# A change to a kernel

A Trainium2 kernel in raw Bass. Each change is traced through the code before it is run; then its result is given, and at the end why.

## The inputs

From the reference program:

~~~python
kernel_name = 'mk_seq_preln_d2_jaxref_r8_9b7748'
~~~

The reference program's inputs, by name, type and shape:

~~~text
L0_attn_x: float32 [1, 1024, 256]
L0_attn_Wq: float32 [256, 2048]
L0_attn_Wk: float32 [256, 2048]
L0_attn_Wv: float32 [256, 2048]
L0_attn_Wo: float32 [2048, 256]
L0_attn_betas: float32 [1, 16, 1, 128]
L0_ffn_gate_w: float32 [16, 256]
L0_ffn_w_gate_up: float32 [16, 256, 352]
L0_ffn_w_down: float32 [16, 176, 256]
L0_ffn_shared_gate_up: float32 [256, 704]
L0_ffn_shared_down: float32 [352, 256]
L1_attn_W_Q: float32 [256, 256]
L1_attn_W_K: float32 [256, 256]
L1_attn_W_V: float32 [256, 256]
L1_ffn_router_w: float32 [8, 256]
L1_ffn_gate_w: float32 [8, 176, 256]
L1_ffn_up_w: float32 [8, 176, 256]
L1_ffn_down_w: float32 [8, 256, 176]
~~~

## The kernel

This version passes the check below. Parts that the changes do not touch are left out, as marked.

~~~python
from contextlib import ExitStack
import concourse.bass as bass
from concourse import mybir
F32 = mybir.dt.float32
F32R = mybir.dt.float32r
BF16 = mybir.dt.bfloat16
I32 = mybir.dt.int32
ALU = mybir.AluOpType
ACT = mybir.ActivationFunctionType
AX = mybir.AxisListType
P = 128
T = 1024
# ... lines 13 to 15 left out
HALF = T // 2
TPH = NT // 2
EPS = 1e-5
H, DK, SEG = 16, 128, 64
NSEG = T // SEG
HQ = 4
NQ = H // HQ
GROUP = 2
# ... lines 24 to 44 left out
class Norm:
    def __init__(self, nc, ctx, x, ident):
        def sb(name, shape, dt=F32):
            return ctx.enter_context(nc.sbuf_tensor(name, shape, dt))
        def sem(name):
            return ctx.enter_context(nc.semaphore(name))
        self.x, self.ident = x, ident
# ... lines 52 to 63 left out
    def invert(self, pool, n, half):
        tiles = slice(half * TPH, (half + 1) * TPH)
        pool.wait_ge(self.var_eps_done, 2 * n + half + 1)
        pool.tensor_tensor(self.rstd[:, tiles], self.var_eps[:, tiles], self.power[:, tiles], ALU.pow)\
            .then_inc(self.rstd_done, 1)
    def statistics(self, dve, n, half, loaded=None):
        tiles = range(half * TPH, (half + 1) * TPH)
        for j in tiles:
            if loaded is not None and j % 2 == 0:
                dve.wait_ge(loaded[j // 2], 16)
            dve.bn_stats(out=self.stats[:, j, :], in_=self.x[:, j, :]).then_inc(self.stats_done, 1)
        for j in tiles:
# ... lines 76 to 78 left out
        at = slice(half * TPH, (half + 1) * TPH)
        dve.tensor_scalar(self.var_eps[:, at], self.mean_var[:, at, 1], EPS, None, ALU.add)\
# ... lines 81 to 86 left out
    def turn(self, pe, n, half, banks):
        for k in range(KD):
            b = KD * half + k
            pe.wait_ge(self.xn_done, NT * n + (half + 1) * TPH)
            for t in range(TPH):
                last = pe.transpose(banks[b][:, t * P:(t + 1) * P],
                                    self.xn[n][:, half * TPH + t, k * P:(k + 1) * P], self.ident[:, :])
# ... lines 94 to 109 left out
class Carried:
    def __init__(self, nc, ctx):
        def sem(name):
            return ctx.enter_context(nc.semaphore(name))
        self.space = ctx.enter_context(nc.sbuf_tensor("carried", [P, HQ, T], F32))
        flat = self.space[:, :, :].rearrange("p h t -> p (h t)")
        self.tiles = [flat[:, 3 * D * i:3 * D * (i + 1)].rearrange("p (i d) -> p i d", d=D) for i in range(2)]
# ... lines 117 to 126 left out
class SharedTiles:
# ... lines 128 to 139 left out
    def load_first(self, sp, carried):
        for q in range(2):
            self.load(sp, carried.tiles[q], q, carried.tile_loaded[q])
def busy(pe, bank, ident, count):
    for _ in range(count):
        pe.transpose(bank[:, 0:P], ident[:, :], ident[:, :])
# ... lines 146 to 150 left out
def delta_attention(nc, outer, norm, carried, x, ident, ident_ready, scratch, x_in, Wq, Wk, Wv, Wo, betas, mask_in,
                    place_in, next_tiles, signals):
    with ExitStack() as ctx:
        def sb(name, shape, dt=F32):
            return ctx.enter_context(nc.sbuf_tensor(name, shape, dt))
# ... lines 156 to 158 left out
        def bank(name):
            return ctx.enter_context(nc.psum_tensor(name, [P, HALF], F32))
# ... lines 161 to 171 left out
        mask = sb("mask", [P, SEG])
# ... lines 173 to 177 left out
        sqk = sb("sigma", [P, HQ, NT, 4, SEG])
        sk = [sb(f"sigma_k{i}", [P, HALF]) for i in range(2)]
# ... lines 180 to 185 left out
        dl = [[sb(f"minus_delta{g}{par}", [P, GROUP, MC]) for par in range(2)] for g in range(2)]
        sm = sb("scores", [P, NT, SEG])
# ... lines 188 to 222 left out
        STAGES, STEPS = 2 * NQ, NSEG // 2
        early = SEG - SEG // NQ
        AHEAD_AT = {u: [("project", u)] for u in range(7)}
        AHEAD_AT |= {7: [("project", 7), ("turn", 0)], 8: [("turn", 1), ("project", 8)],
                     9: [("turn", 2), ("project", 9)], 10: [("turn", 3), ("project", 10)], 11: [("project", 11)]}
        AT_START = [("project", u) for u in range(9)] + [
            ("turn", 0), ("project", 9), ("turn", 1), ("project", 10), ("turn", 2), ("project", 11), ("turn", 3)]
# ... lines 230 to 242 left out
        with nc.Block() as block:
            @block.sync
            def _(sp):
# ... lines 246 to 284 left out
                of_segment = scratch.rearrange("(b t par r) d -> b par r t d", b=2, t=TPH, par=2)
                for par in range(2):
                    sp.dma_start(y_in[1][par * SEG:par * SEG + early, :, :], of_segment[1, par, 0:early, :, :])\
# ... lines 288 to 295 left out
            def _(pool):
# ... lines 297 to 305 left out
                heads = [slice(h * DK, (h + 1) * DK) for h in range(HQ)]
                def split(i, n, start=None):
                    if start is not None:
# ... lines 309 to 321 left out
                def set_constants():
                    for g in range(2):
                        for par in range(2):
                            rows = slice(par * SEG, (par + 1) * SEG)
                            pool.wait_ge(consts_set, 3 + 2 * (2 * g + par))
                            pool.memset(dl[g][par][:, :, :], 0.0).then_inc(consts_set, 1)
                            pool.wait_ge(consts_set, 4 + 2 * (2 * g + par))
                            pool.memset(dl[g][par][rows, :, DK:MC], -1.0).then_inc(consts_set, 1)
                    pool.wait_ge(consts_set, 11)
                    pool.memset(probs[:, :, :], 0.0).then_inc(consts_set, 1)
                def shift_scores(n):
                    pool.wait_ge(max_ready, n + 1)
                    pool.tensor_tensor(sm[:, :, :], sm[:, :, :], mx[:, :].unsqueeze(2).to_broadcast([P, NT, SEG]),
                                       ALU.subtract).then_inc(shifted, 1)
                def probabilities(n, before=True):
# ... lines 337 to 339 left out
                    for par in range(2):
                        rows = slice(par * SEG, (par + 1) * SEG)
                        pool.tensor_tensor(probs[rows, :, par * SEG:(par + 1) * SEG], sm[rows, :, :],
                                           rs[rows, :].unsqueeze(2).to_broadcast([SEG, NT, SEG]), ALU.mult)\
# ... lines 344 to 380 left out
            def _(pe):
# ... lines 382 to 391 left out
                def project(n, half, u, free=None, at_start=None):
                    b = A[PROJECT_BANK[u]] if at_start is None else at_start
                    if free is not None:
                        pe.wait_ge(*free)
                    if u % 4 == 0:
                        pe.wait_ge(low_done, 3 * n + u // 4 + 1)
                    if at_start is not None:
                        pass
                    elif 2 <= u < 8:
                        pe.wait_ge(qk_copied, 8 * n + u - 1)
                    elif u == 8:
                        pe.wait_ge(skt_copied, 4 * n + 1)
                    elif u > 8:
                        pe.wait_ge(v_copied, 4 * n + u - 8)
                    for k in range(KD):
                        if u < 8:
                            i, h = u // 4, u % 4
                            cols = slice(half * HALF, (half + 1) * HALF)
                            last = split3(pe, b[:, :],
                                          (w_high[i][:, k, h * DK:(h + 1) * DK], w_low[i][:, k, h * DK:(h + 1) * DK]),
                                          (xh[:, k, cols], xl[:, k, cols]), k == 0, k == KD - 1)
                        else:
                            j = half * TPH + u - 8
                            last = split3(pe, b[:, :], (xh[:, k, j * P:(j + 1) * P], xl[:, k, j * P:(j + 1) * P]),
                                          (w_high[0][:, k, :], w_low[0][:, k, :]), k == 0, k == KD - 1)
                    last.then_inc(proj_ready, 1)
                def turn_sigma_k(n, half, h, at_start=None):
                    b = A[SIGMA_K_BANK[h]] if at_start is None else at_start
                    if at_start is not None:
# ... lines 421 to 426 left out
                    for t in range(TPH):
                        last = pe.transpose(b[:, t * P:(t + 1) * P], sk[h % 2][:, t * P:(t + 1) * P], ident[:, :])
                    last.then_inc(skt_ready, 1)
                def seed(g):
                    pe.matmul(MM[g][:, 0:GROUP * MC], ident[:, :], start[:, :], start=True, stop=True,
                              skip_group_check=True).then_inc(upd_ready[g], 1)
                def read_memory(it, g, s):
                    pair, par = s // 2, s % 2
                    pe.wait_ge(mem_copied[g], 16 * it + s + 1)
                    for hh in range(GROUP):
                        last = pe.matmul(KQ[g][:, hh * MC:(hh + 1) * MC],
                                         sqk[:, GROUP * g + hh, pair, 2 * par:2 * par + 2, :], mz[g][:, hh, :],
                                         start=True, stop=True)
                    last.then_inc(kq_ready[g], 1)
                def update_memory(it, g, s):
                    pair, par = s // 2, s % 2
                    pe.wait_ge(dl_ready[g], 15 * it + s + 1)
                    for hh in range(GROUP):
                        last = pe.matmul(MM[g][:, hh * MC:(hh + 1) * MC], skt[:, GROUP * g + hh, pair, :],
                                         dl[g][par][:, hh, :], start=False, stop=True, skip_group_check=True)
                    last.then_inc(upd_ready[g], 1)
                def scores(n, half, pp):
                    for s in range(STEPS):
                        for hh in range(GROUP):
                            h, pair, par = GROUP * pp + hh, s // 2, s % 2
                            seg = slice((half * STEPS + s) * SEG, (half * STEPS + s + 1) * SEG)
                            at = (hh * TPH + pair) * SEG
                            last = pe.matmul(L[0][par * SEG:(par + 1) * SEG, at:at + SEG], qT[:, h, seg], kT[:, h, seg],
                                             start=True, stop=True)
                    last.then_inc(sc_ready, 1)
                def turn_probs(n, pp, hh):
                    for t in range(TPH):
                        last = pe.transpose(L[hh][:, t * P:(t + 1) * P], probs[:, hh * TPH + t, :], ident[:, :])
# ... lines 460 to 467 left out
                def turn_reading(half, h):
                    for t in range(TPH):
                        last = pe.transpose(L[READINGS_BANK[h]][:, t * P:(t + 1) * P], read[:, half, h, t, :], ident[:, :])
# ... lines 471 to 477 left out
                def slot(it, half, m, first, last):
# ... lines 479 to 513 left out
                    if ahead:
                        for what, u in AHEAD_AT.get(m, ()):
# ... lines 516 to 523 left out
                            project(n + 1, 1 - half, u, free)
# ... lines 525 to 553 left out
                for i, (what, u) in enumerate(AT_START):
# ... lines 555 to 560 left out
                    else:
                        project(0, 0, u, None, norm_banks[i % 4])
                wait_copied("project", 11)
# ... lines 564 to 587 left out
            def _(act):
# ... lines 589 to 594 left out
                def copy_projection(n, half, u, at_start=None):
                    bank = A[PROJECT_BANK[u]] if at_start is None else at_start
# ... lines 597 to 605 left out
                def copy_sigma_k(n, half, h, at_start=None):
                    bank = A[SIGMA_K_BANK[h]] if at_start is None else at_start
# ... lines 608 to 615 left out
                def scale_reading(it, g, s):
                    half, pair, par = s // STEPS, s % STEPS // 2, s % 2
                    rows = slice(SEG, P) if par == 0 else slice(0, SEG)
# ... lines 619 to 641 left out
                def copy_ahead(it, half, m, last):
                    n = 2 * it + half
                    if not (last and half):
                        for what, u in AHEAD_AT.get(m - 1, ()):
                            (copy_sigma_k if what == "turn" else copy_projection)(n + 1, 1 - half, u)
                def slot(it, half, m, first, last):
                    n = 2 * it + half
                    if m == 0 and not first:
                        copy_out(n - 2, None)
                    if m in (4, 9):
                        exp_scores(n, m // 8)
                    if m in (9, 13):
                        copy_probs(n, (m - 9) // 4)
                    if m in (11, 15):
                        if m == 11 and not half:
                            act.wait_ge(beta_q_set, it + 1)
                        scale_local(n, half, (m - 11) // 4)
                def turn(it, first, last):
                    for half in range(2):
                        for at in range(STEPS):
                            s = half * STEPS + at
                            copy_ahead(it, half, 2 * at, last)
                            copy_memory(it, 1, s)
                            scale_reading(it, 0, s)
                            slot(it, half, 2 * at, first, last)
                            copy_ahead(it, half, 2 * at + 1, last)
                            if s < NSEG - 1:
                                copy_memory(it, 0, s + 1)
                            elif not last:
                                copy_memory(it, 0, NSEG)
                            scale_reading(it, 1, s)
                            slot(it, half, 2 * at + 1, first, last)
                for i, (what, u) in enumerate(AT_START):
                    (copy_sigma_k if what == "turn" else copy_projection)(0, 0, u, norm_banks[i % 4])
                copy_memory(0, 0, 0)
                all_turns(act, turn)
                copy_out(STAGES - 2)
                copy_out(STAGES - 1)
            @block.vector
            def _(dve):
                for half in range(2):
                    norm.statistics(dve, 0, half, x_loaded)
                for half in range(2):
                    norm.normalise(dve, 0, half)
                dve.wait_ge(high_done, 1)
                dve.tensor_tensor(w_low[0][:, :, :], w_staged[:, :, :], fr(w_high[0][:, :, :]), ALU.subtract)\
                   .then_inc(low_done, 1)
                for half in range(2):
                    norm.low(dve, 0, half, norm_banks)
                dve.wait_ge(beta_exp, 1)
                dve.tensor_scalar(beta_e[:, :], beta_e[:, :], 1.0, None, ALU.add).then_inc(beta_step, 1)
                dve.wait_ge(beta_step, 1)
# ... lines 694 to 701 stand in the diff
                    dve.tensor_scalar(e[u % 2][:, :], e[u % 2][:, :], 1.0, None, ALU.min).then_inc(exp_capped, 1)
                    dve.wait_ge(exp_capped, 8 * n + u + 1)
                    natural = (qT, kT)[i][:, h, half * HALF:(half + 1) * HALF]
                    if i:
                        if u >= 6:
                            dve.wait_ge(skt_ready, 4 * n + u - 5)
# ... lines 708 to 721 stand in the diff
                    rows = slice(par * SEG, (par + 1) * SEG)
                    dve.wait_ge(kq_ready[g], 16 * it + s + 1)
                    both = KQ[g][:, 0:GROUP * MC].rearrange("p (h c) -> p h c", h=GROUP)
                    dve.reciprocal(nr[g][:, :], both[:, :, DK]).then_inc(nr_ready[g], 1)
                    if s == NSEG - 1:
                        return
                    dve.wait_ge(nr_ready[g], 16 * it + s + 1)
                    for hh in range(GROUP):
                        h = GROUP * g + hh
                        last = dve.scalar_tensor_tensor(
                            out=dl[g][par][rows, hh, 0:DK], in0=KQ[g][rows, hh * MC:hh * MC + DK],
                            scalar=nr[g][rows, hh:hh + 1], in1=v[rows, pair, h * DK:(h + 1) * DK],
                            op0=ALU.mult, op1=ALU.subtract)
                    last.then_inc(dl_ready[g], 1)
                def mask_scores(n, before):
                    if before:
                        dve.wait_ge(p_ready, 2 * n)
                    dve.wait_ge(sc_ready, n + 1)
                    dve.scalar_tensor_tensor(
                        out=sm[:, :, :], in0=L[0][:, :].rearrange("p (a c) -> p a c", a=NT), scalar=SCORE_SCALE,
                        in1=mask[:, :].unsqueeze(1).to_broadcast([P, NT, SEG]), op0=ALU.mult, op1=ALU.add)\
                       .then_inc(masked, 1)
                    dve.wait_ge(masked, n + 1)
                    dve.tensor_reduce(mx[:, :], sm[:, :, :], AX.X, ALU.max).then_inc(max_ready, 1)
                def sum_exp(n):
                    dve.wait_ge(exp_ready, n + 1)
                    dve.tensor_reduce(ssum[:, :], sm[:, :, :], AX.X, ALU.add).then_inc(sum_ready, 1)
                    dve.wait_ge(sum_ready, n + 1)
                    dve.reciprocal(rs[:, :], ssum[:, :]).then_inc(inv_ready, 1)
                def add_reading(n, half, h):
                    dve.wait_ge(at_ready, 4 * n + h + 1)
                    src = L[READINGS_BANK[h]][:, :].rearrange("p (a b c) -> p a b c", b=2, c=SEG)
                    dst = att[:, half, h, :].rearrange("p (a b c) -> p a b c", b=2, c=SEG)
                    for par in range(2):
                        last = dve.scalar_tensor_tensor(
                            out=dst[:, :, par, :], in0=src[:, :, 1 - par, :], scalar=beta_q[:, h:h + 1],
                            in1=dst[:, :, par, :], op0=ALU.mult, op1=ALU.add)
                    last.then_inc(att_ready, 1)
                def set_beta(it):
                    dve.tensor_scalar(beta_q[:, :], beta[:, bass.ts(it, HQ)], 1.0, None, ALU.mult)
                    dve.tensor_scalar(one_less_q[:, :], one_less_beta[:, bass.ts(it, HQ)], 1.0, None, ALU.mult)\
                       .then_inc(beta_q_set, 1)
                def slot(it, half, m, first, last):
                    n = 2 * it + half
                    ahead, behind = not (last and half), not (first and not half)
                    if ahead:
                        for what, u in AHEAD_AT.get(m - 2, ()):
                            if what == "project" and u < 8:
                                sigma(n + 1, 1 - half, u)
                    if behind and m - 1 in READINGS_AT:
                        add_reading(n - 1, 1 - half, READINGS_AT[m - 1])
                    if m in (1, 7):
# ... lines 774 to 796 left out
                dve.tensor_tensor(x[:, 0:TPH, :], x[:, 0:TPH, :], y_in[0], ALU.add).then_inc(x_added, 1)
# ... lines 798 to 801 left out
                for par in range(2):
                    rows = slice(par * SEG, par * SEG + early)
                    dve.tensor_tensor(x[rows, TPH:NT, :], x[rows, TPH:NT, :], y_in[1][rows, :, :], ALU.add)\
# ... lines 805 to 807 left out
                for b in range(2):
                    dve.wait_ge(placed, b + 1)
                    at = slice(TPH + 2 * b, TPH + 2 * b + 2)
                    dve.tensor_tensor(x[:, at, :], x[:, at, :], L[b][:, :].rearrange("p (t d) -> p t d", d=D), ALU.add)
def sparse_layer(block, nc, outer, norm, carried, x, ident, ident_ready, tag, experts, picks, w, tiles=None, next_w=None,
                 out=None, signals=(), earlier_done=None):
    with ExitStack() as ctx:
        def sb(name, shape, dt=F32):
            return ctx.enter_context(nc.sbuf_tensor(f"{name}_{tag}", shape, dt))
        def sem(name):
            return outer.enter_context(nc.semaphore(f"{name}_{tag}"))
        def bank(name):
            return ctx.enter_context(nc.psum_tensor(f"{name}_{tag}", [P, HALF], F32))
        E, K, KT = experts, picks, picks * NT
        NB = blocks_of(E, K)
        shared = tiles is not None
        units = 2 * len(tiles.rows) if shared else 0
        N = 1 if shared else 3
        BEHIND = 4 if out is None else 0
        RING, ROW = (4, D) if out is None else (8, 2 * D)
        acc = [bank(f"down{i}") for i in range(4)]
        G, R, UP = bank("gate"), bank("routing"), [bank(f"up{i}") for i in range(2)]
        GU, XT, Y, HT = UP, (G, R), acc[0:2], acc[2:4]
        COUNTS = 2 * NT * E
        SLOTS = slice(COUNTS + (NT + 1) * E, COUNTS + (NT + 1) * E + 2 * NB)
        xh, xl = norm.xh, norm.xl
        rows = nc.dram_tensor(f"rows_{tag}", (T, ROW), F32).ap()
        if out is None:
# ... lines 836 to 839 left out
        consts = carried.next_table if out is not None else sb("consts", [P, table.shape[1]])
# ... lines 841 to 845 left out
        router = carried.next_router if out is not None else sb("router", [P, KD, E])
        if shared:
            stage = [*carried.tiles, sb("stage", [P, 3, D])]
# ... lines 849 to 864 left out
        before, begin = sb("before", [P, E, E]), sb("begin", [P, E])
# ... lines 866 to 868 left out
        slot_int, block_at = sb("slot_int", [P, KT], I32), sb("block_at", [P, KT])
# ... lines 870 to 882 left out
        if out is None:
# ... lines 884 to 888 left out
        if out is None:
# ... lines 890 to 915 left out
        def join(engine, half, k, part=range(TPH)):
# ... lines 917 to 919 left out
            for t in (half * TPH + i for i in part):
                engine.scalar_tensor_tensor(
                    out=x[:, t, :], in0=y[k][half][:, t - half * TPH, :], scalar=share[:, k, t:t + 1],
                    in1=x[:, t, :], op0=ALU.mult, op1=ALU.add).then_inc(joined, 1)
# ... lines 924 to 926 left out
        def _(sp):
            if out is None:
# ... lines 929 to 936 left out
            if shared:
                tiles.load(sp, stage[2], 2, stage_loaded)
# ... lines 939 to 946 left out
            if out is None:
# ... lines 948 to 955 left out
        def _(pool):
            if shared:
# ... lines 958 to 965 left out
                last = tiles.rows[2]
# ... lines 967 to 1000 left out
            def scatter(b):
                pool.wait_ge(y_copied, b + 1)
                to = bass.IndirectOffsetOnAxis(ap=scatter_at[:, b:b + 1], axis=0)
                if out is None:
# ... lines 1005 to 1010 left out
            pool.wait_ge(rows_stored, 32 if out is None else 64)
# ... lines 1012 to 1015 left out
            for b in range(NB):
                if b + RING < NB:
                    pool.wait_ge(xt_ready if out is None else y_copied, b + 1)
# ... lines 1019 to 1024 left out
        def _(pe):
            pe.wait_ge(ident_ready, 2)
            norm.turn(pe, N, 0, acc)
            def logits(half):
# ... lines 1029 to 1034 left out
                for t in range(half * TPH, (half + 1) * TPH):
                    tok = slice(t * P, (t + 1) * P)
# ... lines 1037 to 1049 left out
            def project(n, i):
                q, half = n // 2, n % 2
                count, cols = tiles.rows[q], slice(half * HALF, (half + 1) * HALF)
                if half == 0 and i == 0:
                    pe.wait_ge(split_done, q + 1)
                if i == 0 and n:
                    pe.wait_ge(silu_done, n)
                if i == 1 and n >= 2:
                    pe.wait_ge(h1_done, n - 1)
                for k in range(KD):
                    of = slice(k * P, k * P + count)
                    last = split3(pe, (G, UP[n % 2])[i][0:count, :], (w_high[q][:, i, of], w_low[q][:, i, of]),
                                  (xh[:, k, cols], xl[:, k, cols]), k == 0, k == KD - 1)
                last.then_inc((g_ready, u_ready)[i], 1)
            def gate_up(n):
                project(n, 0)
                project(n, 1)
            def down(n):
                q, half = n // 2, n % 2
                count = tiles.rows[q]
                pe.wait_ge(hl_done, n + 1)
                d = (w_high[q][0:count, 2, :], w_low[q][0:count, 2, :])
                for t in range(TPH):
                    tok = slice(t * P, (t + 1) * P)
                    last = split3(pe, acc[2 * half + t // 2][:, t % 2 * D:(t % 2 + 1) * D],
# ... lines 1075 to 1097 left out
            def number_shares():
                pe.wait_ge(share_done, 3)
                for i in range(NT):
                    for j in range(3):
                        last = pe.matmul(HT[1][:, 0:NB], in_slot[:, i, :], shares[:, i, j, :],
                                         start=i + j == 0, stop=i == NT - 1 and j == 2, skip_group_check=True)
                last.then_inc(shares_ready, 1)
            def turn_rows(b):
                pe.wait_ge(gathered[b % RING], 16 * (b // RING + 1))
                if b < 2:
                    pe.wait_ge(lists_ready, 1)
                else:
                    pe.wait_ge(xt_copied, b - 1)
                for k in range(KD):
                    last = pe.transpose(XT[b % 2][:, k * P:(k + 1) * P], xs[b % RING][:, k * P:(k + 1) * P],
                                        ident[:, :])
                last.then_inc(xt_ready, 1)
            def block_gate_up(b, first):
                pe.wait_ge(xt_copied, b + 1)
                if b >= 2:
                    pe.wait_ge(block_gated, b - 1)
                for k in range(KD):
                    last = pe.matmul(GU[b % 2][:, 0:2 * INTER], xT[b % 2][:, k, :],
                                     flat[:, bass.ds(first + k * 2 * INTER, 2 * INTER)],
                                     start=k == 0, stop=k == KD - 1)
                last.then_inc(gu_ready, 1)
            def turn_hidden(b):
                pe.wait_ge(block_gated, b + 1)
                if b >= 2:
                    pe.wait_ge(ht_copied, b - 1)
                for k in range(KD):
                    last = pe.transpose(HT[b % 2][:, k * P:(k + 1) * P], h[b % 2][:, k * P:(k + 1) * P], ident[:, :])
                last.then_inc(ht_ready, 1)
            def block_down(b, first):
                pe.wait_ge(ht_copied, b + 1)
                if b >= 2:
                    pe.wait_ge(y_copied, b - 1)
                for k, count in enumerate((P, INTER - P)):
                    last = pe.matmul(Y[b % 2][:, 0:D], hT[b % 2][0:count, k, :],
                                     flat[0:count, bass.ds(first + 4 * INTER + k * D, D)],
                                     start=k == 0, stop=k == 1)
                last.then_inc(y_ready, 1)
            if shared:
                norm.wait_split(pe, N, 0)
                project(0, 0)
                norm.turn(pe, N, 1, acc)
                project(0, 1)
                logits(0)
                logits(1)
                gate_up(1)
                down(0)
                count_tokens()
                gate_up(2)
                down(1)
                gate_up(3)
                down(2)
                gate_up(4)
                number_slots()
                down(3)
                gate_up(5)
                down(4)
# ... lines 1159 to 1174 stand in the diff
                down(5)
            pe.wait_ge(experts_ready, 1)
            firsts = {b: find_weights(b) for b in range(2)}
            pe.wait_ge(weights_loaded, 16 * E)
# ... lines 1179 to 1184 stand in the diff
                if shared and b == 1:
                    pe.wait_ge(added, 4)
                if 0 <= b - 1 < NB:
                    turn_hidden(b - 1)
                if b >= 2:
                    block_down(b - 2, firsts[b - 2])
        @block.scalar
        def _(act):
            def store_rows(half):
                act.wait_ge(norm.xn_done, NT * N + (half + 1) * TPH)
                act.dma_start(rows[half * HALF:(half + 1) * HALF, 0:D].rearrange("(t p) d -> p t d", p=P),
                              norm.xn[N][:, half * TPH:(half + 1) * TPH, :]).then_inc(rows_stored, 16)
            def silu(n):
                half, count = n % 2, tiles.rows[n // 2]
                act.wait_ge(g_ready, n + 1)
                act.activation(sg[half][0:count, :], G[0:count, :], ACT.Silu).then_inc(silu_done, 1)
            def high(n):
                half, count = n % 2, tiles.rows[n // 2]
                act.wait_ge(h1_done, n + 1)
                if n >= 2:
                    act.wait_ge(down_done, n - 1)
                act.activation(h_high[half][0:count, :], ht[half][0:count, :], ACT.Copy).then_inc(hh_done, 1)
            def copy_turned(half):
                for k in range(KD):
                    b = KD * half + k
                    act.wait_ge(norm.xT_done, 4 * N + b + 1)
                    act.activation(turned[:, k, half * HALF:(half + 1) * HALF], acc[b][:, :], ACT.Copy)\
                       .then_inc(turned_done, 1)
            if shared:
                act.wait_ge(carried.tile_loaded[0], 48)
                act.activation(w_high[0][:, :, :], stage[0][:, :, :], ACT.Copy).then_inc(high_done, 1)
                norm.high(act, N, 0, acc)
                store_rows(0)
                silu(0)
                norm.high(act, N, 1, acc)
                store_rows(1)
                high(0)
                for n in range(1, units):
                    silu(n)
                    high(n)
            else:
                store_rows(0)
                copy_turned(0)
                store_rows(1)
                copy_turned(1)
                act.wait_ge(to_exp, 1)
                act.activation(inverse[:, :], total[:, :], ACT.Exp).then_inc(exp_done, 1)
            def copy_rows(b):
                act.wait_ge(xt_ready, b + 1)
                if b >= 2:
                    act.wait_ge(gu_ready, b - 1)
                act.activation(xT[b % 2][:, :, :], XT[b % 2][:, 0:D].rearrange("p (k c) -> p k c", k=KD), ACT.Copy)\
# ... lines 1237 to 1249 left out
            for b in range(NB + 2):
# ... lines 1251 to 1254 left out
                if b >= 2 and out is None:
# ... lines 1256 to 1261 left out
        def _(dve):
# ... lines 1263 to 1276 left out
            def without_best():
                step(dve.scalar_tensor_tensor(out=s2[:, :, :], in0=best[:, 0, :, :], scalar=-LARGE, in1=s[:, :, :],
                                              op0=ALU.mult, op1=ALU.add))
            def copy_logits():
                dve.wait_ge(table_loaded, 16)
                dve.wait_ge(l_ready, 2)
                if shared:
                    both = R[:, 0:2 * NT * E].rearrange("p (t a e) -> p t a e", t=NT, a=2)
                    step(dve.tensor_copy(s[:, :, :], both[:, :, 0, :]))
                    step(dve.tensor_tensor(s[:, :, :], s[:, :, :], both[:, :, 1, :], ALU.add))
                else:
                    step(dve.tensor_copy(s[:, :, :], R[:, 0:NT * E].rearrange("p (t e) -> p t e", t=NT)))
            def first_slots():
# ... lines 1290 to 1292 left out
                step(dve.tensor_reduce(blocks_e[:, :], over[:, :, :], AX.X, ALU.add))
                step(dve.tensor_tensor(before[:, :, :], blocks_e[:, :].unsqueeze(1).to_broadcast([P, E, E]),
                                       const("earlier").rearrange("p (a b) -> p a b", b=E), ALU.mult))
                step(dve.tensor_reduce(begin[:, :], before[:, :, :], AX.X, ALU.add))
            def find_slot_shares():
                dve.wait_ge(exp_done, 1)
                step(dve.tensor_scalar(inverse[:, :], inverse[:, :], 1.0, None, ALU.add))
# ... lines 1300 to 1310 left out
            def find_slots():
                step(dve.tensor_tensor(place[:, :, :], R[:, COUNTS:COUNTS + NT * E].rearrange("p (t e) -> p t e", t=NT),
                                       begin[:, :].unsqueeze(1).to_broadcast([P, NT, E]), ALU.add))
# ... lines 1314 to 1316 left out
                step(dve.tensor_reduce(pos[:, :], picked[:, :, :, :].rearrange("p k t e -> p (k t) e"), AX.X, ALU.add))
                step(dve.tensor_copy(pos_int[:, :], pos[:, :]))
            def split_slots():
                step(dve.tensor_scalar(slot_int[:, :], pos_int[:, :], P - 1, None, ALU.bitwise_and))
                step(dve.tensor_tensor(block_at[:, :], pos[:, :], slot_int[:, :], ALU.subtract))
                step(dve.tensor_tensor(in_block[:, :, :], const("block").unsqueeze(1).to_broadcast([P, KT, NB]),
                                       block_at[:, :].unsqueeze(2).to_broadcast([P, KT, NB]), ALU.is_equal))
# ... lines 1324 to 1332 left out
            def write_lists():
                dve.wait_ge(numbered, 1)
                step(dve.tensor_copy(number[:, :], R[:, SLOTS]))
                step(dve.tensor_scalar(number[:, 0:NB], number[:, 0:NB], float(P), -float(P), ALU.mult, ALU.add))
                step(dve.tensor_tensor(gather_f[:, :], number[:, 0:NB], number[:, NB:2 * NB], ALU.add))
# ... lines 1338 to 1342 left out
                dve.tensor_tensor(scatter_at[:, :], gather_f[:, :], empty[:, :], ALU.add).then_inc(lists_ready, 1)
            def find_experts():
                step(dve.scalar_tensor_tensor(out=end[:, :], in0=blocks_e[:, :], scalar=float(P), in1=begin[:, :],
                                              op0=ALU.mult, op1=ALU.add))
                step(dve.tensor_scalar(ended[:, :], end[:, :], const("first"), None, ALU.is_le))
                step(dve.tensor_reduce(expert_f[:, :], ended[:, :], AX.X, ALU.add))
                dve.tensor_scalar(weight_at[:, :], expert_f[:, :], float(E - 1), float(WIDE), ALU.min, ALU.mult)\
                   .then_inc(experts_ready, 1)
            def hidden(n):
                half, count = n % 2, tiles.rows[n // 2]
                dve.wait_ge(u_ready, n + 1)
                dve.wait_ge(silu_done, n + 1)
                dve.tensor_tensor(ht[half][0:count, :], sg[half][0:count, :], UP[half][0:count, :], ALU.mult)\
                   .then_inc(h1_done, 1)
            def hidden_low(n):
                half, count = n % 2, tiles.rows[n // 2]
# ... lines 1359 to 1362 left out
            if shared:
                norm.low(dve, N, 0, acc)
            norm.normalise(dve, N, 1)
            if shared:
                norm.low(dve, N, 1, acc)
# ... lines 1368 to 1370 left out
            if shared:
# ... lines 1372 to 1375 left out
                dve.tensor_tensor(chosen[:, :, :], best[:, 0, :, :], best[:, 1, :, :], ALU.add)\
# ... lines 1377 to 1396 left out
                for half in range(2):
                    dve.wait_ge(down_done, units - 1 + half)
                    for b in (2 * half, 2 * half + 1):
                        dve.tensor_tensor(x[:, 2 * b:2 * b + 2, :], x[:, 2 * b:2 * b + 2, :],
                                          acc[b][:, :].rearrange("p (t d) -> p t d", t=2), ALU.add)\
# ... lines 1402 to 1429 left out
            def join_rows(b):
# ... lines 1431 to 1433 left out
                dve.scalar_tensor_tensor(out=ys[b % RING][:, :], in0=Y[b % 2][:, 0:D],
                                         scalar=slot_share[:, b:b + 1], in1=xs[b % RING][:, D:2 * D],
                                         op0=ALU.mult, op1=ALU.add).then_inc(y_copied, 1)
            for b in range(NB + 2):
# ... lines 1438 to 1441 left out
                if b >= 2 and out is not None:
                    join_rows(b - 2)
            def find_shares():
                dve.wait_ge(exp_done, 2)
                step(dve.tensor_reduce(total[:, :], s[:, :, :], AX.X, ALU.add))
# ... lines 1447 to 1464 left out
def retention(block, nc, outer, norm, carried, x, ident, ident_ready, tables, decay_in, join_last, read_back, next_w):
    with ExitStack() as ctx:
        def sb(name, shape, dt=F32):
            return ctx.enter_context(nc.sbuf_tensor(f"{name}_r", shape, dt))
        def sem(name):
            return outer.enter_context(nc.semaphore(f"{name}_r"))
# ... lines 1471 to 1490 left out
        units = [(0, 0), (1, 0), (0, 1), (1, 1)]
        unit_banks = [(B[4], B[5]), (B[6], B[7]), (B[0], B[1]), (B[2], B[3])]
        chunks = [(i, c, min(HALF, T - c)) for i in range(NT) for c in range(i * P, T, HALF)]
        chunks_to = [sum(1 for c in chunks if c[0] <= i) for i in range(NT)]
        @block.sync
        def _(sp):
            sp.wait_ge(read_back, 16 * K0)
            for i, t in enumerate(tables):
                sp.dma_start(cos_sin[:, i, :], t).then_inc(tables_loaded, 16)
            sp.dma_start(decay[:, :], decay_in).then_inc(decay_loaded, 16)
            sp.wait_ge(norm.xn_done, NT * 2 + TPH)
            sp.dma_start(carried.next_router[:, :, :], next_w["router"].rearrange("(k p) e -> p k e", p=P))\
              .then_inc(carried.next_router_loaded, 16)
            sp.dma_start(carried.next_table[:, :], next_w["table"]).then_inc(carried.next_table_loaded, 16)
        @block.gpsimd
        def _(pool):
            pool.memset(ones[:, :], 1.0).then_inc(ones_set, 1)
            pool.wait_ge(ones_set, 1)
            for i in range(3):
                pool.wait_ge(w_loaded[i], 16)
                if i:
                    pool.tensor_tensor(w_high[i][:, :, :], w_stage[i][:, :, :],
                                       ones[:, 0:1].unsqueeze(2).to_broadcast([P, KD, D]), ALU.mult)\
                        .then_inc(high_done, 1)
                pool.wait_ge(high_done, i + 1)
                pool.tensor_tensor(w_low[i][:, :, :], w_stage[i][:, :, :], fr(w_high[i][:, :, :]),
                                   ALU.subtract).then_inc(w_split, 1)
            for half in range(2):
                norm.invert(pool, 2, half)
            for u in range(4):
                if u >= 2:
                    pool.wait_ge(qk_split, u - 1)
                for part, op in ((0, ALU.subtract), (1, ALU.add)):
                    pool.wait_ge(prod_done, 2 * u + part + 1)
                    pool.tensor_tensor(turned[u % 2][:, part, :], prod[u % 2][:, 2 * part, :],
                                       prod[u % 2][:, 2 * part + 1, :], op).then_inc(turn_done, 1)
            norm.invert(pool, 3, 0)
        @block.tensor
        def _(pe):
            pe.wait_ge(norm.stats_done, NT * 2 + 1)
            busy(pe, B[7], ident, 16)
            norm.turn(pe, 2, 0, B[0:4])
            busy(pe, B[7], ident, 14)
            def project(u):
                qk, half = units[u]
                norm.wait_split(pe, 2, half)
                pe.wait_ge(w_split, qk + 1)
                cols = slice(half * HALF, (half + 1) * HALF)
                for c in range(KD):
                    for k in range(KD):
                        last = split3(pe, unit_banks[u][c][:, :],
                                      (w_high[qk][:, k, c * P:(c + 1) * P], w_low[qk][:, k, c * P:(c + 1) * P]),
# ... lines 1543 to 1550 stand in the diff
            for j in range(NT):
                if j % 4 == 0:
                    pe.wait_ge(prod_done, j // 2 + 2)
                for k in range(KD):
                    last = split3(pe, B[4 + j // 2][:, j % 2 * D:(j % 2 + 1) * D],
                                  (xh[:, k, j * P:(j + 1) * P], xl[:, k, j * P:(j + 1) * P]),
                                  (w_high[2][:, k, :], w_low[2][:, k, :]), k == 0, k == KD - 1)
                last.then_inc(v_ready, 1)
            def scores(i):
                for n, (tile, c, w) in enumerate(chunks):
                    if tile != i:
                        continue
                    pe.wait_ge(qk_split, 3 + i // TPH)
                    if n == 2:
                        pe.wait_ge(prod_done, 8)
                    if n >= 4:
                        pe.wait_ge(att_done, n - 3)
                    for k in range(KD):
                        last = split3(pe, B[n % 4][:, 0:w],
                                      (qk_high[1][:, k, i * P:(i + 1) * P], qk_low[1][:, k, i * P:(i + 1) * P]),
                                      (qk_high[0][:, k, c:c + w], qk_low[0][:, k, c:c + w]), k == 0, k == KD - 1)
                    last.then_inc(s_ready, 1)
            def output(i):
                pe.wait_ge(v_copied, 4)
                pe.wait_ge(att_done, chunks_to[i])
                for j in range(i, NT):
                    last = pe.matmul(B[4 + j // 2][:, j % 2 * D:(j % 2 + 1) * D], att[i][:, (j - i) * P:(j - i + 1) * P],
                                     v[:, i, :], start=(i == 0 and j % 2 == 0), stop=True, skip_group_check=True)
                    if j == i and i % 2:
                        last.then_inc(out_ready, 1)
            scores(0)
            for i in range(NT):
                if i < NT - 1:
                    scores(i + 1)
                output(i)
        @block.scalar
        def _(act):
            act.wait_ge(w_loaded[0], 16)
            act.activation(w_high[0][:, :, :], w_stage[0][:, :, :], ACT.Copy).then_inc(high_done, 1)
            for half in range(2):
                norm.high(act, 2, half, B[0:4])
            def high(u):
                qk, half = units[u]
                act.wait_ge(turn_done, 2 * u + 2)
                act.activation(qk_high[qk][:, :, half * HALF:(half + 1) * HALF], turned[u % 2][:, :, :], ACT.Copy)\
                   .then_inc(qk_high_done, 1)
            def copy_v(b):
                act.wait_ge(v_ready, 2 * b + 2)
                act.activation(v[:, 2 * b:2 * b + 2, :], B[4 + b][:, :].rearrange("p (t d) -> p t d", t=2), ACT.Copy)\
                   .then_inc(v_copied, 1)
            high(0)
            high(1)
            copy_v(0)
# ... lines 1604 to 1609 left out
        def _(dve):
# ... lines 1611 to 1618 left out
            def products(u):
                qk, half = units[u]
                cols = slice(half * HALF, (half + 1) * HALF)
# ... lines 1622 to 1629 left out
            def low(u):
                qk, half = units[u]
                cols = slice(half * HALF, (half + 1) * HALF)
# ... lines 1633 to 1650 left out
            def add_half(half):
                for b in (2 * half, 2 * half + 1):
                    dve.wait_ge(out_ready, b + 1)
                    dve.tensor_tensor(x[:, 2 * b:2 * b + 2, :], x[:, 2 * b:2 * b + 2, :],
                                      B[4 + b][:, :].rearrange("p (t d) -> p t d", t=2), ALU.add).then_inc(added, 1)
# ... lines 1656 to 1664 left out
def build(nc, ins, out):
    with ExitStack() as outer:
        x = outer.enter_context(nc.sbuf_tensor("x", [P, NT, D], F32))
        ident = outer.enter_context(nc.sbuf_tensor("ident", [P, P], F32))
        ident_ready = outer.enter_context(nc.semaphore("ident_ready"))
        norm = Norm(nc, outer, x, ident)
        with nc.Block() as block:
            @block.gpsimd
            def _(pool):
                pool.memset(ident[:, :], 0.0).then_inc(ident_ready, 1)
                pool.wait_ge(ident_ready, 1)
                pool.affine_select(out=ident[:, :], in_=ident[:, :], compare_op=ALU.not_equal, fill=1.0, base=0,
# ... lines 1677 to 1682 left out
        tiles = SharedTiles(mixture0)
        carried = Carried(nc, outer)
        signals = []
        common = nc, outer, norm, carried, x, ident, ident_ready
        delta_attention(*common, scratch, ins["L0_attn_x"], ins["L0_attn_Wq"], ins["L0_attn_Wk"], ins["L0_attn_Wv"],
                        ins["L0_attn_Wo"], ins["betas_by_head"], ins["causal_mask"],
                        ins["place_rows"], tiles, signals)
        with nc.Block(no_gpsimd_drain=True) as block:
            join_last, read_back = sparse_layer(
                block, *common, "e0", E0, K0, mixture0, tiles,
# ... lines 1693 to 1702 left out
        "earlier": np.tile((P * (np.arange(experts)[None, :] < np.arange(experts)[:, None])).reshape(-1), (P, 1)),
# ... lines 1704 to 1713 left out
def shape_constants(np):
    s = np.arange(P)[:, None] % SEG
    tables = {"causal_mask": np.where(np.arange(SEG)[None, :] <= s, 0.0, -LARGE)}
    row, per_turn = np.arange(P), SEG // NQ
    head, segment, m = row // 32, row % 32 // 4, row % 4
    place = np.zeros((P, TPH, P))
    place[row, segment // 2, segment % 2 * SEG + (NQ - 1) * per_turn + 4 * head + m] = 1.0
# ... lines 1721 to 1765 left out
~~~

## The check

Each version is built for the chip and then run in the instruction-level simulator with its race detector on. The run must end, and the outputs must be finite and agree with the reference within bounds. A version can fail by a data race, a semaphore race, a deadlock, NaN or inf, wrong values, a read of memory that it has not written, or a refusal by the build. The simulator fills memory that was never written with NaN and refuses most reads of bytes that still belong to an earlier tile. The race detector takes semaphore waits and drains, with what follows from them, as order. Queue order serves between TensorE's matmuls and transposes, except in the row-tile case below; on another engine it does not order a compute instruction's write after an earlier compute instruction's read, whatever the distance. It also counts as data races, when nothing orders them, two engines on one PSUM bank and 32-partition quadrant, reads included; two matmuls from different row tiles of one tiling mode into one bank and quadrant; and two Pool instructions in which different Q7 cores both read or both write the same 16 partitions, the cores being counted from each operand's start partition. A wait on an engine's compute instruction covers its earlier compute instructions. Most reads of SBUF or PSUM bytes last written under another tensor's name are refused, padding included.

## Change 1, to the kernel above

~~~diff
--- before.py
+++ after.py
@@ -694,8 +694,8 @@
                 dve.reciprocal(beta[:, :], beta_e[:, :]).then_inc(beta_step, 1)
                 dve.wait_ge(beta_step, 2)
                 dve.tensor_scalar(one_less_beta[:, :], beta[:, :], -1.0, 1.0, ALU.mult, ALU.add).then_inc(beta_step, 1)
-                def by_segment(t, par):
-                    return t.rearrange("p (a b c) -> p a b c", b=2, c=SEG)[:, :, par, :]
+                def by_segment(t):
+                    return t.rearrange("p (t a c) -> p t a c", a=2, c=SEG)
                 def sigma(n, half, u):
                     i, h = u // 4, u % 4
                     dve.wait_ge(qk_copied, 8 * n + u + 1)
@@ -708,14 +708,12 @@
                         dve.scalar_tensor_tensor(out=sk[h % 2][:, :], in0=natural, scalar=0.0, in1=e[u % 2][:, :],
                                                  op0=ALU.max, op1=ALU.add).then_inc(sk_ready, 1)
                         dve.wait_ge(sk_ready, 4 * n + h + 1)
-                    for par in range(2):
-                        block_at = 1 + par if i == 0 else 3 * par
-                        out = sqk[:, h, half * TPH:(half + 1) * TPH, block_at, :]
-                        if i:
-                            last = dve.tensor_copy(out, by_segment(sk[h % 2][:, :], par))
-                        else:
-                            last = dve.scalar_tensor_tensor(out=out, in0=by_segment(natural, par), scalar=0.0,
-                                                            in1=by_segment(e[u % 2][:, :], par), op0=ALU.max, op1=ALU.add)
+                    tiles = slice(half * TPH, (half + 1) * TPH)
+                    if i:
+                        last = dve.tensor_copy(sqk[:, h, tiles, 0:4:3, :], by_segment(sk[h % 2][:, :]))
+                    else:
+                        last = dve.scalar_tensor_tensor(out=sqk[:, h, tiles, 1:3, :], in0=by_segment(natural), scalar=0.0,
+                                                        in1=by_segment(e[u % 2][:, :]), op0=ALU.max, op1=ALU.add)
                     last.then_inc(sigma_ready, 1)
                 def step(it, g, s):
                     pair, par = s // 2, s % 2
@@ -1159,16 +1157,15 @@
                 pe.wait_ge(silu_done, units)
             else:
                 logits(0)
+                busy(pe, acc[0], ident, 16)
                 norm.turn(pe, N, 1, acc)
+                busy(pe, acc[0], ident, 8)
                 logits(1)
                 count_tokens()
                 number_slots()
-                busy(pe, UP[1], ident, 16)
+                busy(pe, acc[0], ident, 34)
             def find_weights(b):
                 return pe.value_load(weight_at[b:b + 1, 0:1], min_val=0, max_val=(E - 1) * WIDE)
-            if out is not None:
-                number_shares()
-                busy(pe, UP[1], ident, 6)
             turn_rows(0)
             turn_rows(1)
             if shared:
@@ -1179,6 +1176,8 @@
             for b in range(NB + 2):
                 if b < NB:
                     block_gate_up(b, firsts[b])
+                if out is not None and b == 0:
+                    number_shares()
                 if b + 2 < NB:
                     firsts[b + 2] = find_weights(b + 2)
                     turn_rows(b + 2)
@@ -1543,8 +1542,8 @@
                                       (xh[:, k, cols], xl[:, k, cols]), k == 0, k == KD - 1)
                     last.then_inc(proj_ready, 1)
             project(0)
+            project(1)
             norm.turn(pe, 2, 1, B[0:4])
-            project(1)
             project(2)
             project(3)
             pe.wait_ge(w_split, 3)
~~~

### Trace

1. The hunks, in order.
 - `by_segment(t)` now returns the view `p t a c` (a=2, c=SEG) instead of one `par` slice.
 - In `sigma`, the two instructions of `for par in range(2)` become one, into `sqk[:, h, tiles, 0:4:3, :]` or `sqk[:, h, tiles, 1:3, :]`. Semaphore `sigma_ready` is incremented by it.
 - In the unshared arm of `sparse_layer`'s PE program, `busy` on `acc[0]` is added with 16, 8 and 34 transposes, and `busy(pe, UP[1], ident, 16)` goes.
 - `number_shares()` and `busy(pe, UP[1], ident, 6)` ahead of `turn_rows(0)` are removed.
 - `number_shares()` reappears in the block loop at `b == 0`, after `block_gate_up(0, ...)`. It touches `HT[1]` = `acc[3]`, `share_done` and `shares_ready`.
 - In `retention`, `project(1)` moves ahead of `norm.turn(pe, 2, 1, B[0:4])`.

2. Indices of `sigma`. T=1024 and P=128 give eight tiles, HALF=512 and TPH=4. The old view split 512 columns as (a=4, b=2, c=64) and took b=par. The new one splits them as (t=4, a=2, c=64) and keeps both, so column 128t+64a+c is element (t,a,c) in each. For i=0 the old targets were `1 + par`, blocks 1 and 2; `1:3` gives 1 and 2. For i=1 they were `3 * par`, blocks 0 and 3; `0:4:3` gives indices 0 and 3, two of them. Shapes agree: [128,4,2,64] on every side. First unit u=0 (h=0, half 0) fills tiles 0..3, middle u=5 (i=1, h=1) fills blocks 0 and 3, and last u=7 with half=1 fills tiles 4..7. The same bytes get the same values.

3. Is the new operand legal? The output rows have steps 256, then 64 or 192, then 1, in fp32 elements: three free dimensions beside partitions. The Trainium skill gives an operand a 4-D layout with the partitions from dim 0; for the two-tensor layout it speaks of three 3-D patterns. In the `1:3` form the block and column steps join into a run of 128, and the inputs are contiguous, so even a narrow count holds. The `0:4:3` form is only in `tensor_copy`, with furthest block 3 of 4, inside the row. All operands start at partition 0 in SBUF or in the place they had before, so no quadrant mismatch arises.

4. Is an ordering lost with the second instruction? `last.then_inc(sigma_ready, 1)` fired once per unit and still does. The copy reads `sk[h % 2]` after `dve.wait_ge(sk_ready, 4 * n + h + 1)`, and the i=0 form reads `e[u % 2]` after `exp_capped`. Both waits stand before the changed lines. The write range over `sqk` is the union of the old two and nothing sits between them. Closed.

5. `busy(pe, acc[0], ident, 16)` after `logits(0)`. `norm.turn(pe, N, 0, acc)` put half 0 into `acc[0]` and `acc[1]` (b = KD*half+k, KD=2). The unshared ACT reads them in `copy_turned(0)`: `act.activation(turned[...], acc[b][:, :], ACT.Copy)` with `.then_inc(turned_done, 1)`. Can the transposes overwrite or collide with that read? `logits` lines 1029 to 1034 and 1037 onward are left out, so its wait is not printed. However, ACT writes `turned` and increments `turned_done` in the same instruction that reads `acc[0]`. Logits over half 0 contract the full D from the turned activations, so any ordering that makes `turned[:, 0, ...]` complete for PE also completes the read of `acc[0]`. `norm.high` and `norm.low` over `acc` are under `if shared`, so no other engine is seen reading `acc[0]` here.

6. The second `busy`, 8 transposes. `norm.turn(pe, N, 1, acc)` has just written `acc[2]` and `acc[3]`, which ACT reads in `copy_turned(1)`. `acc[0]` is another bank, so no collision. The transposes leave `xT_done` alone.

7. The third `busy`, 34 transposes after `number_slots()`. The next user of `acc[0]` is `Y[0]`, from `block_down(0)` with `start=k == 0`, also PE, which overwrites columns 0..255. `join_rows(0)` reads it after that. The printed DVE routing reads `R`, not `acc[0]`. `ident` has long been ready through `pe.wait_ge(ident_ready, 2)`. Dropping the `UP[1]` transposes removes only scratch writes: `GU[1]` is first filled by `block_gate_up(1)` with `start=k == 0`.

8. `number_shares` in its new place, the bank. It writes `HT[1][:, 0:NB]`, `acc[3]`. Its previous contents were half 1 of the turned rows, read by ACT before `logits(1)` can run. Next PE write there: `turn_hidden(1)`, called at b=2. The trip order is: b=0, `block_gate_up(0)`, `number_shares`, `turn_rows(2)`; b=1, `block_gate_up(1)`, `turn_hidden(0)` into `HT[0]`; b=2, `block_gate_up(2)`, `turn_hidden(1)`. The shares still come before the overwrite. `turn_hidden(1)` waits `block_gated` 2; the DVE program and that wait are unchanged, so a read of `HT[1]` ahead of that gate stays covered. A read only after that gate would not have been ordered before the overwrite in the old code either.

9. Can the move close a wait cycle? Before `number_shares`, PE now needs `experts_ready` 1, `weights_loaded`, `gathered`, `lists_ready` 1 and `xt_copied` 1 (in `block_gate_up(0)`). `copy_rows(0)` on ACT waits `xt_ready` and sits after `Exp`, which needs `to_exp`. None of these visibly waits for `shares_ready`. A cycle needs DVE to wait for `shares_ready` before it issues `write_lists` or `find_experts`; the place of that DVE wait is left out. If it comes after the lists and experts, even ahead of gating block 0, block 0's gate matmuls do not need DVE any further: PE reaches `number_shares` and releases it. The first visible consumer is `join_rows(b - 2)` at b=2, through `slot_share`. This is the one unclosed point.

10. Does later PE work wait on the shares too early? `turn_hidden(0)` needs `block_gated` 1, and is issued after `number_shares`. `block_down(2)` needs `y_copied` 1, at b=4. Both follow b=0. `pe.wait_ge(share_done, 3)` depends on `find_slot_shares`, which needs `exp_done` 1, given by ACT before its block loop. Closed. `turn_rows(1)` overwrites `R` (`XT[1]`) after `lists_ready`; `number_shares` uses no `R`, so running after it loses nothing.

11. Retention. `units[1]` is (1, 0): banks `B[6]`, `B[7]`, half 0 columns, `w_split` 2. `norm.turn(pe, 2, 1, B[0:4])` writes `B[2]`, `B[3]`. No bank is shared between the swapped pieces. The `busy` on `B[7]` is earlier on PE.

12. Is there a hang there? `norm.wait_split(pe, 2, 0)` is already met by `project(0)`. On Pool, all three `w_split` increments come in the loop before `norm.invert(pool, 2, half)`, and half 0's normalised rows need that inversion. So `w_split` is 3 before `turn(2, 0)` can proceed and `project(1)` meets no new wait. `proj_ready` is still incremented for u=0, 1, 2, 3 in order, so `products(u)` counts are the same. `project(2)` waits on the split of half 1, produced from the turn now directly before it, as before. Closed.

13. Weighing. Indices, shapes, banks and counts all close. The riskiest new access is the write of `HT[1]` by the late `number_shares`, kept before `turn_hidden(1)` by PE order and released by waits independent of it. The remaining doubt is the unseen DVE position of the `shares_ready` wait, which would hang the run if placed ahead of `write_lists` or `find_experts`. The forecast is a pass, with deadlock as the second possibility.

Verdict before the run: it passes the check (chance of passing: 80 in 100).

### Result

The version passed the check. It also gave the right result on a Trainium2 chip.

## Why change 1 passed

A near version failed with a data race:

~~~text
PsumBankConflict: PSUM bank conflict (core 0): PE WRITE(up1_e1) and the earlier DVE READ(bank7_r) both use PSUM bank 7, partitions 0-31, and nothing orders them: the earlier instruction is DVE instruction #951 and engine PE is only synchronized with DVE instructions through #949.
Prior Instruction I-8143 : DVE TensorTensor wait:S[out_ready_r]>=4 out=[dt.float32@x_set+1536:[[2048, 128], [1, 512]]] in=[dt.float32@x_set+1536:[[2048, 128], [1, 512]], dt.float32@bank7_r_set:[[512, 128], [1, 512]]] op=AluOpType.add  update:S[added_r]++1
[cut]
~~~

From that version to this one:

~~~diff
--- before.py
+++ after.py
@@ -1158,11 +1158,11 @@
             else:
                 logits(0)
-                busy(pe, UP[1], ident, 16)
+                busy(pe, acc[0], ident, 16)
                 norm.turn(pe, N, 1, acc)
-                busy(pe, UP[1], ident, 8)
+                busy(pe, acc[0], ident, 8)
                 logits(1)
                 count_tokens()
                 number_slots()
-                busy(pe, UP[1], ident, 34)
+                busy(pe, acc[0], ident, 34)
             def find_weights(b):
                 return pe.value_load(weight_at[b:b + 1, 0:1], min_val=0, max_val=(E - 1) * WIDE)
~~~

The place most easily broken is the first added filler, `busy(pe, acc[0], ident, 16)`, between `logits(0)` and `norm.turn(pe, N, 1, acc)`. In the unshared layer the PSUM list is `acc` (4), `G`, `R`, `UP` (2), so `UP[1]` is the eighth bank; the message confirms `up1_e1` as bank 7, the one `bank7_r` held. The near version put the filler there. At that point PE has passed only half 0's `xn_done` wait, while retention's `add_half(1)` still reads `B[7]` (`out_ready_r` >= 4, x offset 1536, tiles 6 and 7). PE is known ordered only through DVE #949; the read is #951. That the writer is the 16-transpose filler is likely, since the message prints no PE id; the later ones follow half 1's `xn_done`, hence the adds into half 1.

`acc[0]` is bank 0. Retention's `output(i)` waits `att_done` up to `chunks_to[i]`, covering the score reads of `B[0:4]`, and `norm.turn(pe, N, 0, acc)` already writes that bank. The later ACT read in `copy_turned(0)` must precede `logits(0)`, whose wait is left out. The deciding rule, two engines on one bank and quadrant unordered, is the check's, and the Trainium skill's PSUM page reports it as a hardware error. In the kernel before the change, the `UP[1]` filler came after half 1's turn, which protected it.

The trace in hindsight. The forecast was right. Step 5 carried it for `acc[0]`: it tested the ACT read of the turned half. It is incomplete: neither step 5 nor step 7 asked which readers from `retention` still held the physical banks, the hazard the near version met, and step 7 discussed `UP[1]` only as scratch. Step 5's order rests on the left-out `logits` wait, step 8's on the same lines, and step 10's link from `share_done` to `find_slot_shares` on left-out increments. The result settles step 9's doubt: the unseen `shares_ready` wait makes no cycle with `number_shares` at `b == 0`. It also settles that the strided `0:4:3` output and the retention swap are accepted; the run on the chip gave the right result.

To carry over. When filler matmuls are added early in a layer, map their PSUM bank to the previous layer's tensor names and check that a wait already passed by PE covers the last read of that bank by the other engines.
